# A change to a kernel

A Trainium2 kernel in raw Bass. Each change is traced through the code before it is run; then its result is given, and at the end why.

## The inputs

From the reference program:

~~~python
kernel_name = 'mk_xattn_ffn_d2_seqx_r8_28faa9'
~~~

The reference program's inputs, by name, type and shape:

~~~text
x: float32 [4, 512, 128]
ctx_1024: float32 [4, 77, 128]
mask_BxSxS2_ik0: int32 [4, 512, 77]
L0_xattn_fm_w: float32 [8, 8]
L0_xattn_fm_b: float32 [8]
L0_xattn_fc_w: float32 [128, 256]
L0_xattn_fc_b: float32 [128]
L0_ffn_gate_W: float32 [128, 8]
L0_ffn_W1: float32 [8, 128, 64]
L0_ffn_b1: float32 [8, 64]
L0_ffn_W2: float32 [8, 64, 128]
L0_ffn_b2: float32 [8, 128]
L0_ffn_Ws1: float32 [128, 64]
L0_ffn_bs1: float32 [64]
L0_ffn_Ws2: float32 [64, 128]
L0_ffn_bs2: float32 [128]
L0_ffn_route_scale: float32 []
L1_xattn_Wq: float32 [128, 128]
L1_xattn_bq: float32 [128]
L1_xattn_Wk: float32 [128, 128]
L1_xattn_bk: float32 [128]
L1_xattn_Wv: float32 [128, 128]
L1_xattn_bv: float32 [128]
L1_xattn_Wo: float32 [128, 128]
L1_xattn_bo: float32 [128]
L1_ffn_gate_w: float32 [8, 128]
L1_ffn_gate_up_w: float32 [8, 1024, 128]
L1_ffn_down_w: float32 [8, 128, 512]
~~~

## The kernel

This version passes the check below. Parts that the changes do not touch are left out, as marked.

~~~python
from contextlib import ExitStack
import concourse.bass as bass
from concourse import mybir
F32 = mybir.dt.float32
F32R = mybir.dt.float32r
BF16 = mybir.dt.bfloat16
I32 = mybir.dt.int32
ALU = mybir.AluOpType
ACT = mybir.ActivationFunctionType
AX = mybir.AxisListType
P = 128
NB, SEQ, D = 4, 512, 128
NI = SEQ // P
KEYS = 77
# ... lines 15 to 18 left out
E0, H0 = 8, 64
E1, F1 = 8, 512
WR = 3
NT = NB * NI
CH = 2
ROWS = NT * P
NBLK = CH * NT + E1 - 1
EPS = 1e-5
BIG = 3.0e38
SCALE = float(D) ** -0.5
UNROLL = 4
LOOP0 = 4
LOOP1 = LOOP0 + (NBLK - 1 - LOOP0) // UNROLL * UNROLL
# ... lines 32 to 38 stand in the diff
UNIT_GROUPS = ((0, 3), (3, 4), (4, 6), (6, 8))
def chunks_of_step(m):
    c = m - LAG
# ... lines 42 to 48 stand in the diff
    first = c * P // KEYS
    last = (c * P + chunk_rows(c) - 1) // KEYS
    return first, last + 1
def two_layer_kernel(nc, A, out):
    with ExitStack() as ctx:
        def sem(name):
            return ctx.enter_context(nc.semaphore(name))
        def sb(name, shape, dt=F32, at=ctx):
            return at.enter_context(nc.sbuf_tensor(name, shape, dt))
        ps = ctx.enter_context(nc.psum_tensor("ps", [P, 8, 512], F32))
        bank = [ps[:, i, :] for i in range(8)]
        x = sb("x", [P, NB, NI, D])
        xb = sb("xb", [P, NB, NI, D])
        xn = sb("xn", [P, NB, NI, D])
        xnT = sb("xnT", [P, NB, SEQ])
# ... lines 64 to 66 left out
        ident = sb("ident", [P, P])
# ... lines 68 to 72 left out
        fcT = sb("fcT", [P, 2, D])
        W1 = sb("W1", [P, E0 * H0])
        Ws1 = sb("Ws1", [P, H0])
        gate0 = sb("gate0", [P, E0])
# ... lines 77 to 84 left out
        gate1 = sb("gate1", [P, E1])
# ... lines 86 to 90 left out
        iota8 = sb("iota8", [P, NT, E0])
        sel = sb("sel", [3 * HEADS, 2, NC * P], BF16)
        selG = sb("selG", [3 * E0, 4, P], BF16)
        r_s = sb("r_s", [P, NT, E0])
        r_a = sb("r_a", [P, NT, E0])
        r_b = sb("r_b", [P, NT, E0])
# ... lines 97 to 102 stand in the diff
        wnat = sb("wnat", [P, 4, D], at=l0)
        wT = sb("wT", [P, 3, D], at=l0)
        bqkv = sb("bqkv", [P, 3], at=l0)
# ... lines 106 to 133 left out
        early.close()
        ex = sb("ex", [P, RING, SEQ], at=l0)
        rec = sb("rec", [P, UNITS, HH], at=l0)
# ... lines 137 to 142 stand in the diff
        prT = sb("prT", [KEYS, 2, SEQ])
        srec = sb("srec", [P, 2, NI])
        upn = sb("upn", [P, WR, 8, D])
        dnn = sb("dnn", [P, WR, F1])
        uphi = sb("uphi", [P, E1 * 2 * F1], F32R)
        uplo = sb("uplo", [P, E1 * 2 * F1], F32R)
        dnT = sb("dnT", [P, E1 * F1])
# ... lines 150 to 154 left out
        before = sb("before", [P, E1, E1])
# ... lines 156 to 171 left out
        m_pe = sb("m_pe", [P, CH, NT, E1])
        m_k = sb("m_k", [1, NBLK, E1])
        m_kf = sb("m_kf", [1, NBLK])
        blk_e = sb("blk_e", [1, NBLK], I32)
        m_pack = sb("m_pack", [1, NBLK])
        blk_es = sb("blk_es", [1, NBLK], I32)
        inv = sb("inv", [P, 2, NBLK])
# ... lines 179 to 209 stand in the diff
        ld_x = [load_sem(f"x{b}") for b in range(NB)]
        ld_ctx, ld_fm, ld_w, ld_small, ld_mask = (load_sem(n) for n in ("ctx", "fm", "w", "small", "mask"))
# ... lines 212 to 214 left out
        pool_ident, pool_const, pool_mask, pool_ind, pool_kb = (sem("pool_" + n) for n in ("ident", "const", "mask", "ind", "kb"))
        pool_xb, pool_var, pool_rstd, pool_q = (sem("pool_" + n) for n in ("xb", "var", "rstd", "q"))
# ... lines 217 to 221 left out
        dve_mv, dve_xn, pe_xT, xT_ready = sem("dve_mv"), sem("dve_xn"), sem("pe_xT"), sem("act_xT")
        pe_z, act_qhi, act_q, dve_q = sem("pe_z"), sem("act_qhi"), sem("act_q"), sem("dve_q")
        pe_max, dve_max, dve_nm, pe_nmT, act_nmT = (sem(n) for n in ("pe_max", "dve_max", "dve_nm", "pe_nmT", "act_nmT"))
        pe_sc, act_ex, pe_av, dve_on, pe_onT, act_onT, pe_fc = (
            sem(n) for n in ("pe_sc", "act_ex", "pe_av", "dve_on", "pe_onT", "act_onT", "pe_fc"))
        dve_x = sem("dve_x")
        pe_lg, act_lg, dve_g, pe_gT, dve_gT, pe_G, pe_h, act_h, dve_hg, pe_y = (
            sem(n) for n in ("pe_lg", "act_lg", "dve_g", "pe_gT", "dve_gT", "pe_G", "pe_h", "act_h", "dve_hg", "pe_y"))
        pe_s1, dve_s1, act_s1, pe_pT, act_pT, pe_o1 = (sem(n) for n in ("pe_s1", "dve_s1", "act_s1", "pe_pT", "act_pT", "pe_o1"))
        pe_upT, act_upT, dve_upT = sem("pe_upT"), sem("act_upT"), sem("dve_upT")
# ... lines 232 to 253 left out
        def _(sp):
# ... lines 255 to 267 left out
            sp.dma_start(W1[:, :].rearrange("d (e h) -> d e h", e=E0), A["L0_ffn_W1"].rearrange("e d h -> d e h")).then_inc(ld_small, 16)
            sp.dma_start(Ws1[:, :], A["L0_ffn_Ws1"]).then_inc(ld_small, 16)
            sp.dma_start(gate0[:, :], A["L0_ffn_gate_W"]).then_inc(ld_small, 16)
# ... lines 271 to 275 left out
            for t in range(3):
                sp.dma_start(b2[E0 * t:E0 * t + E0, :], A["L0_ffn_b2"]).then_inc(ld_small, 16)
# ... lines 278 to 280 left out
            sp.wait_ge(pe_fc, NB)
            sp.wait_ge(dve_on, len(UNIT_GROUPS) * NB)
            sp.wait_ge(act_onT, NB * NI)
# ... lines 284 to 289 left out
            for b in range(NB):
                sp.wait_ge(dve_xn, (3 * NB + b + 1) * NI)
                sp.dma_start(xn_dram[b * SEQ:(b + 1) * SEQ, :].rearrange("(i p) d -> p i d", p=P), xn[:, b, :, :]).then_inc(xn_stored, 16)
# ... lines 293 to 305 left out
        def wide(ap, *shape):
            return ap.to_broadcast(list(shape))
        @block.gpsimd
        def _(g):
# ... lines 310 to 355 left out
            for b in range(NB):
                for half in range(2):
                    if b == half == 0:
                        g.wait_ge(dve_kf, 4)
                    g.tensor_tensor(kblo[:, b, half, :].bitcast(F32R).rearrange("p (h k) -> p h k", h=HH),
                                    wide(kflo[:, half, b * KEYS:(b + 1) * KEYS].bitcast(F32).unsqueeze(1), P, HH, KEYS),
                                    wide(maskK[:, :].unsqueeze(2), P, HH, KEYS), ALU.mult).then_inc(pool_kb, 1)
# ... lines 363 to 411 left out
            def scatter(k):
                g.wait_ge(dve_y1, k + 1)
                g.indirect_dma_start(y_dram, bass.IndirectOffsetOnAxis(ap=dst_row[:, k:k + 1], axis=0),
                                     yb[:, k % 2, :], None).then_inc(scattered[k % 2], 16)
# ... lines 416 to 424 left out
        def _(v):
            link = [0]
            def step(ins):
                link[0] += 1
                ins.then_inc(dve_link, 1)
            def settle():
                v.wait_ge(dve_link, link[0])
            def layernorm_stats(b):
                for i in range(NI):
                    step(v.bn_stats(stats[:, b, i, :], x[:, b, i, :]))
                settle()
                for i in range(NI):
                    ins = v.bn_aggr(mv[:, b, i, :], stats[:, b, i, :])
                    if i < NI - 1:
                        step(ins)
                settle()
                ins.then_inc(dve_mv, 1)
            def layernorm_apply(k, b):
                v.wait_ge(pool_rstd, k * NB + b + 1)
# ... lines 444 to 469 stand in the diff
                settle()
                step(v.tensor_tensor(m[:, 0, t], m[:, 0, t], m[:, 5, t], ALU.mult))
                step(v.tensor_tensor(m[:, 2, t], m[:, 2, t], m[:, 5, t], ALU.mult))
                settle()
            v.wait_ge(ld_fm, 16 * N_FM)
            v.tensor_copy(fmrep[:, :, :], wide(fm[:, 0:HD].unsqueeze(1), HD, HEADS, HD)).then_inc(dve_c, 1)
# ... lines 476 to 481 left out
            for half in range(2):
                for s in range(2):
                    v.tensor_tensor(Wz[:, half, :, s, :], wide(fmT[:, 0:HD].unsqueeze(1), P, HH, HD),
                                    wide(mask16[:, s, half * HH:half * HH + HH].unsqueeze(2), P, HH, HD),
                                    ALU.mult).then_inc(dve_Wz, 1)
# ... lines 487 to 498 left out
            for b in range(NB):
                for half in range(2):
                    v.tensor_tensor(kbhi[:, b, half, :].rearrange("p (h k) -> p h k", h=HH),
                                    wide(kfhi[:, half, b * KEYS:(b + 1) * KEYS].bitcast(F32).unsqueeze(1), P, HH, KEYS),
                                    wide(maskK[:, :].unsqueeze(2), P, HH, KEYS), ALU.mult).then_inc(dve_kb, 1)
# ... lines 504 to 511 left out
            def max_of(b, j):
                i, half = divmod(j, 2)
                v.wait_ge(pe_max, b * 2 * NI + j + 1)
                v.tensor_reduce(mx[:, b % 2, i, half * HH:half * HH + HH].rearrange("p (a h) -> p a h", a=2),
                                ps[:, 4:6, 0:HK // 2].rearrange("p a (h k) -> p a h k", h=HH // 2),
                                AX.X, ALU.max).then_inc(dve_max, 1)
            def negate_max(b):
                v.wait_ge(dve_max, (b + 1) * 2 * NI)
# ... lines 520 to 528 left out
                v.tensor_tensor(nm[:, b % 2, :, 2, :], r, nm[:, b % 2, :, 1, :], ALU.subtract).then_inc(dve_nm, 1)
            def normalise(b, groups):
                v.wait_ge(pe_av, NJ * (b + 1))
                if b >= 1:
                    v.wait_ge(pe_onT, NI * b)
                for u0, u1 in groups:
                    av = bank[AV_BANKS[u0 // 3]][:, (u0 % 3) * UNIT:(u0 % 3 + u1 - u0) * UNIT]\
                        .rearrange("p (u h f) -> p u h f", u=u1 - u0, h=HH)
                    step(v.reciprocal(rec[:, u0:u1, :], av[:, :, :, FD]))
                    settle()
                    half, i = divmod(u0, NI)
# ... lines 540 to 547 stand in the diff
                step(v.reciprocal(r_s[:, t, :], r_s[:, t, :]))
# ... lines 549 to 555 stand in the diff
                step(v.tensor_tensor(g3r[:, t, :], r_o1[:, t, :], r_o2[:, t, :], ALU.add))
                settle()
                step(v.tensor_copy(g3[:, t, 0, :], g3r[:, t, :]))
                settle()
                step(v.tensor_tensor(g3r[:, t, :], g3r[:, t, :], g3[:, t, 0, :], ALU.subtract))
                settle()
# ... lines 562 to 567 stand in the diff
            for m in range(STEPS):
                b, j = divmod(m, NJ)
                if b >= 1 and j in (1, 2):
                    normalise(b - 1, UNIT_GROUPS[2 * j - 2:2 * j])
                if b + 1 < NB and j < 2 * NI:
# ... lines 573 to 594 stand in the diff
                        n = 4 * b + c
                        v.wait_ge(act_h, 5 * b + c + 1)
# ... lines 597 to 603 stand in the diff
                    v.tensor_tensor(x[:, b - 1, :, :].rearrange("p i d -> p (i d)"), bank[5 + (b - 1) % 2],
                                    xb[:, b - 1, :, :].rearrange("p i d -> p (i d)"), ALU.add).then_inc(dve_x, 1)
                    v.wait_ge(dve_x, NB + b)
                    layernorm_stats(b - 1)
# ... lines 608 to 614 stand in the diff
                s = sc[:, b % 2]
                step(v.tensor_tensor(s, bank[4 + b % 2][:, 0:NI * KEYS].rearrange("p (i k) -> p i k", i=NI),
                                     maskb[:, b, :].rearrange("p (i k) -> p i k", i=NI), ALU.add))
                settle()
                step(v.tensor_reduce(scm[:, b % 2, :], s, AX.X, ALU.max))
# ... lines 620 to 632 stand in the diff
                settle()
                v.wait_ge(pool_xb, 2 * NB + b + 1)
                for t in range(NI):
                    ins = v.scalar_tensor_tensor(out=x[:, b, t, :], in0=o[:, t // 2, t % 2, 0:D], scalar=srec[:, b % 2, t:t + 1],
                                                 in1=xb[:, b, t, :], op0=ALU.mult, op1=ALU.add)
                    if t < NI - 1:
                        step(ins)
                ins.then_inc(dve_x, 1)
# ... lines 641 to 656 stand in the diff
            step(v.tensor_copy(wgt[:, 0, :], r_m[:, 0, :]))
            step(v.tensor_copy(wgt[:, 1, :], r_m[:, 2, :]))
# ... lines 659 to 713 left out
            q, u, row, t0, t1 = inv[:, 0, :], inv[:, 1, :], row_f[:, 0, :], row_f[:, 1, :], row_f[:, 2, :]
# ... lines 715 to 723 left out
            v.tensor_copy(dst_row[:, :], t1).then_inc(dve_idx, 1)
            def split_xg(k, s):
                v.wait_ge(pe_xg, k + 1)
                v.tensor_copy(xghi[:, s, :], bank[7][:, 0:P]).then_inc(dve_xg, 1)
                v.wait_ge(dve_xg, 2 * k + 1)
                v.tensor_tensor(xglo[:, s, :], bank[7][:, 0:P], xghi[:, s, :].bitcast(F32), ALU.subtract).then_inc(dve_xg, 1)
            def gate_up(k, s, first=False):
# ... lines 731 to 733 left out
                v.tensor_tensor(hh[:, s, :], gl[:, s, :], bank[2 + s], ALU.mult).then_inc(dve_h, 1)
            def copy_y(k, s, first=False):
# ... lines 736 to 738 left out
                v.tensor_copy(yb[:, s, :], bank[6][:, 0:D]).then_inc(dve_y1, 1)
# ... lines 740 to 770 left out
        def _(s):
            def copy_xT(k, b, src):
                s.wait_ge(pe_xT, k * NB + b + 1)
                s.activation(xnT[:, b, :], src, ACT.Copy).then_inc(xT_ready, 1)
            for half in range(2):
                s.wait_ge(pe_kz, half + 1)
                s.wait_ge(dve_fmT, 1)
                s.activation(kf[:, half, :], bank[2 + half][:, 0:NB * KEYS], ACT.Exp, bias=fmT[:, HD:HD + 1]).then_inc(act_kf, 1)
            for b in range(NB):
                copy_xT(0, b, bank[4 + b % 2])
                for half in range(2):
# ... lines 782 to 785 left out
                    s.activation(qhi[:, b, half, :], bank[half], ACT.Exp, bias=fmT[:, HD:HD + 1]).then_inc(act_qhi, 1)
                    s.activation(qf[:, half, :], bank[half], ACT.Exp, bias=fmT[:, HD:HD + 1]).then_inc(act_q, 1)
                if b == 0:
                    s.wait_ge(pe_wT, 2)
                    s.activation(wT[:, :, :].rearrange("p n d -> p (n d)"), bank[2][:, 0:3 * D], ACT.Copy).then_inc(act_wT, 1)
                    s.activation(fcT[:, :, :].rearrange("p n d -> p (n d)"), bank[3][:, 0:2 * D], ACT.Copy).then_inc(act_wT, 1)
                    s.activation(gate1[:, :], bank[3][:, 2 * D:2 * D + E1], ACT.Copy).then_inc(act_wT, 1)
# ... lines 793 to 797 left out
                elif b == 2:
                    s.wait_ge(pe_ak, 2)
                    s.activation(keyA[:, :], bank[2][:, 0:NB * KEYS], ACT.Copy).then_inc(act_ak, 1)
                    s.activation(keyc[:, :], bank[3][0:1, 0:NB * KEYS], ACT.Copy).then_inc(act_ak, 1)
                else:
                    s.wait_ge(pe_ak, 3)
                    s.activation(Vo[:, :, 0:D], bank[2][0:KEYS, :].rearrange("k (b d) -> k b d", b=NB), ACT.Copy).then_inc(act_ak, 1)
            for n in range(2 * NB):
# ... lines 806 to 808 left out
                for c0, c1, bk in ((0, 4, 2 - 2 * (n % 2)), (4, NC, 3 - 2 * (n % 2))):
                    rows = chunk_rows(c1 - 1)
                    s.activation(Vx[0:rows, n, c0:c1, :, 0:FD],
                                 bank[bk][0:rows, 0:(c1 - c0) * P].rearrange("r (c h f) -> r c h f", h=HH, f=FD),
                                 ACT.Copy).then_inc(act_vx, 1)
# ... lines 814 to 822 stand in the diff
                b, j = divmod(m, NJ)
                if b < NB:
                    rows = chunk_rows(j % NC)
                    s.wait_ge(pe_sc, m + 1)
# ... lines 827 to 841 stand in the diff
            for b in range(NB):
                for c in range(5):
                    n = 5 * b + c
                    s.wait_ge(pe_h, n + 1)
                    if c < 4:
# ... lines 847 to 849 left out
                        s.activation(hraw[:, m % 2, :], bank[1 + n % 2], ACT.Gelu, bias=b1[:, c:c + 1]).then_inc(act_h, 1)
                    else:
# ... lines 852 to 865 stand in the diff
                    cols = slice((2 * e + c) * SEQ, (2 * e + c + 1) * SEQ)
# ... lines 867 to 882 stand in the diff
                if not first:
                    s.wait_ge(dve_h, k - 1)
                s.activation(gl[:, s_, :], bank[s_], ACT.Gelu).then_inc(act_gl, 1)
            def copy_hT(k, s_, first=False):
# ... lines 887 to 889 left out
                s.activation(hhT[:, s_, :, :].rearrange("p c t -> p (c t)"), bank[4], ACT.Copy).then_inc(act_hT, 1)
# ... lines 891 to 903 left out
        def _(pe):
            def mm(out_, lhsT, rhs, start=True, stop=True):
                return pe.matmul(out_, lhsT, rhs, start=start, stop=stop, skip_group_check=True)
            def transpose_xn(k, b, dst):
                for i in range(NI):
                    pe.wait_ge(dve_xn, (k * NB + b) * NI + i + 1)
                    ins = pe.transpose(dst[:, i * P:(i + 1) * P], xn[:, b, i, :], ident[:, :])
                ins.then_inc(pe_xT, 1)
# ... lines 912 to 920 left out
            mm(bank[1][:, HD:HD + 1], isgn[:, :, :, :].rearrange("e h s d -> e (h s d)"), fm[:, HD:HD + 1]).then_inc(pe_fm, 1)
            pe.wait_ge(dve_ctxT, 1)
            pe.wait_ge(dve_Wz, 4)
            for half in range(2):
                mm(bank[2 + half][:, 0:NB * KEYS], Wz[:, half].rearrange("p h s d -> p (h s d)"), ctxT[:, :]).then_inc(pe_kz, 1)
            def fold(b):
                if b == 0:
# ... lines 928 to 934 left out
                    pe.transpose(bank[3][:, 2 * D:2 * D + E1], gate1n[:, :], ident[0:E1, 0:E1]).then_inc(pe_wT, 1)
                elif b == 1:
                    pe.wait_ge(act_wT, 3)
                    for n in range(2):
                        mm(bank[2 + n][:, 0:NB * KEYS], wT[:, n, :], ctxT[:, :]).then_inc(pe_kv, 1)
                elif b == 2:
                    pe.wait_ge(act_kv, 2)
                    mm(bank[2][:, 0:NB * KEYS], wnat[:, 0, :], KT[:, :]).then_inc(pe_ak, 1)
                    mm(bank[3][0:1, 0:NB * KEYS], bqkv[:, 0:1], KT[:, :]).then_inc(pe_ak, 1)
# ... lines 944 to 948 left out
            for b in range(NB):
                if b >= 2:
                    pe.wait_ge(xT_ready, b - 1)
                transpose_xn(0, b, bank[4 + b % 2])
                pe.wait_ge(xT_ready, b + 1)
                for half in range(2):
# ... lines 955 to 957 left out
                    mm(bank[half], Wz[:, half].rearrange("p h s d -> p (h s d)"), xnT[:, b, :]).then_inc(pe_z, 1)
# ... lines 959 to 965 left out
            def max_job(b, j):
                i, half = divmod(j, 2)
                n = b * 2 * NI + j
                if n >= 1:
                    pe.wait_ge(dve_max, n)
# ... lines 971 to 974 left out
            def turn_nm(b):
                pe.wait_ge(dve_nm, b + 1)
                if b >= 2:
                    pe.wait_ge(dve_x, b - 1)
# ... lines 979 to 982 left out
            def score_job(m):
# ... lines 984 to 986 left out
                cols = slice(c * P, c * P + rows)
                o = bank[1 + m % 2][0:rows, :]
                if j == 0:
                    pe.wait_ge(act_nmT, b + 1)
                if m >= 2:
                    pe.wait_ge(act_ex, m - 1)
                mm(o, sel[:, half, cols], nmT[:, b % 2, :], True, False)
# ... lines 994 to 1007 stand in the diff
                rows = chunk_rows(c)
                h0, h1 = chunk_heads(c)
                pe.wait_ge(act_ex, n + 1)
                for i in range(NI):
                    u = half * NI + i
                    if c == 0 and u in (0, 3, 6) and b >= 1:
                        pe.wait_ge(dve_on, len(UNIT_GROUPS) * (b - 1) + {0: 1, 3: 3, 6: 4}[u])
# ... lines 1015 to 1039 left out
            for m in range(STEPS):
                b, j = divmod(m, NJ)
                for n in chunks_of_step(m):
                    value_job(n)
                if b < NB:
# ... lines 1045 to 1089 stand in the diff
                        n = 5 * b + c
                        if n >= 2:
                            pe.wait_ge(act_h, n - 1)
                        if c < 4:
                            mm(bank[1 + n % 2], W1[:, c * P:(c + 1) * P], xnT[:, b, :]).then_inc(pe_h, 1)
                            m = 4 * b + c
                            if c == 0:
                                pe.wait_ge(dve_gT, b + 1)
                            if m >= 2:
                                pe.wait_ge(dve_hg, m - 1)
# ... lines 1100 to 1109 stand in the diff
                    pe.wait_ge(act_h, 5 * b)
                    if p >= 2:
                        pe.wait_ge(dve_x, NB + p - 1)
                    for i in range(NI):
                        o = bank[5 + p % 2][:, i * D:(i + 1) * D]
                        tok = slice(i * P, (i + 1) * P)
                        for c in range(4):
                            mm(o, hg[:, p % 2, c, tok], W2[:, c, :], c == 0, False)
                        mm(o, hs[:, p % 2, tok], Ws2[:, :], False, False)
# ... lines 1119 to 1128 stand in the diff
                for i in range(NI):
                    o = bank[4 + b % 2][:, i * KEYS:(i + 1) * KEYS]
                    mm(o, xnT[:, b, i * P:(i + 1) * P], keyA[:, b * KEYS:(b + 1) * KEYS], True, False)
                    ins = mm(o, ones_row[:, :], keyc[:, b * KEYS:(b + 1) * KEYS], False, True)
                ins.then_inc(pe_s1, 1)
# ... lines 1134 to 1139 stand in the diff
                            pe.wait_ge(act_upT, 3 * e)
                        else:
                            pe.wait_ge(dve_upT, 2 * (e - 1) + c + 1)
                    for j in range(4):
# ... lines 1144 to 1169 stand in the diff
                for t in range(NI):
                    pair, i = divmod(t, 2)
# ... lines 1172 to 1179 stand in the diff
            pe.wait_ge(dve_cnt, 1)
            rank = bank[6][:, 0:(NT + 1) * E1]
            mm(rank, lower[:, :], cnt[:, :, :].rearrange("p t e -> p (t e)"), True, False)
            for t in range(NT):
                left = NT - t
                ins = mm(rank[:, (t + 1) * E1:].rearrange("p (t e) -> p t e", e=E1), onesb[:, :],
# ... lines 1186 to 1192 stand in the diff
            ins.then_inc(pe_inv, 1)
            def turn_xg(k, s, first=False):
                pe.wait_ge(gathered[s], 8 * k - 8 * s + 16)
                if not first:
                    pe.wait_ge(dve_xg, 2 * k)
                pe.transpose(bank[7][:, 0:P], xg[:, s, :], ident[:, :]).then_inc(pe_xg, 1)
            def expert(k):
                return pe.value_load(blk_e[0:1, bass.ds(k, 1)], min_val=0, max_val=E1 - 1)
            def up(k, s, e, first=False):
# ... lines 1202 to 1204 left out
                for a in range(2):
                    o = bank[2 * a + s]
                    cols = bass.ds(e * (2 * F1) + a * F1, F1)
# ... lines 1208 to 1230 left out
            pe.wait_ge(dve_upT, 2 * E1)
# ... lines 1232 to 1249 left out
            last = NBLK - 1
# ... lines 1251 to 1278 left out
~~~

## The check

Each version is built for the chip and then run in the instruction-level simulator with its race detector on. The run must end, and the outputs must be finite and agree with the reference within bounds. A version can fail by a data race, a semaphore race, a deadlock, NaN or inf, wrong values, a read of memory that it has not written, or a refusal by the build. The simulator fills memory that was never written with NaN and refuses most reads of bytes that still belong to an earlier tile. The race detector takes semaphore waits and drains, with what follows from them, as order. Queue order serves between TensorE's matmuls and transposes, except in the row-tile case below; on another engine it does not order a compute instruction's write after an earlier compute instruction's read, whatever the distance. It also counts as data races, when nothing orders them, two engines on one PSUM bank and 32-partition quadrant, reads included; two matmuls from different row tiles of one tiling mode into one bank and quadrant; and two Pool instructions in which different Q7 cores both read or both write the same 16 partitions, the cores being counted from each operand's start partition. A wait on an engine's compute instruction covers its earlier compute instructions. Most reads of SBUF or PSUM bytes last written under another tensor's name are refused, padding included.

## Change 1, to the kernel above

~~~diff
--- before.py
+++ after.py
@@ -32,7 +32,7 @@
 NJ = 2 * NC
 LAG = 2
 RING = 5
-STEPS = NB * NJ + 7
+STEPS = NB * NJ + LAG
 UNITS = 2 * NI
 UNIT = HH * (FD + 1)
 AV_BANKS = (3, 6, 7)
@@ -42,7 +42,7 @@
     if not 0 < c < NB * NJ or c % NJ == 0:
         return []
     return [c - 1, c] if c % NJ == 1 else [c]
-EARLY = NB - 1
+EARLY = 2
 def chunk_rows(c):
     return min(P, HK - c * P)
 def chunk_heads(c):
@@ -97,6 +97,8 @@
         r_o1 = sb("r_o1", [P, NT, E0])
         r_o2 = sb("r_o2", [P, NT, E0])
         r_m = sb("r_m", [P, 6, NT])
+        g3 = sb("g3", [P, NT, 3, E0], BF16)
+        g3r = sb("g3r", [P, NT, E0])
         l0 = ExitStack()
         ctx_tok = sb("ctx_tok", [KEYS, NB, D], at=l0)
         ctxT = sb("ctxT", [P, NB * KEYS], at=l0)
@@ -137,6 +139,25 @@
         on = sb("on", [P, NI, HEADS * FD], at=l0)
         onT = sb("onT", [P, NI, 2, P], at=l0)
         l0.close()
+        mlp = ExitStack()
+        hraw = sb("hraw", [P, 2, SEQ], at=mlp)
+        hg = sb("hg", [P, 2, 4, SEQ], at=mlp)
+        hs = sb("hs", [H0, 2, SEQ], at=mlp)
+        gT3 = sb("gT3", [3 * E0, NB, SEQ], BF16, at=mlp)
+        mlp.close()
+        slots = ExitStack()
+        r_hot = sb("r_hot", [P, CH * NT, P], BF16, at=slots)
+        b_hot = sb("b_hot", [P, CH * NT, NBLK], BF16, at=slots)
+        b_val = sb("b_val", [P, CH * NT, 2, NBLK], BF16, at=slots)
+        slots.close()
+        yc = sb("yc", [P, 2, CH, NI, D])
+        gl = sb("gl", [P, 2, F1])
+        hh = sb("hh", [P, 2, F1])
+        hhT = sb("hhT", [P, 2, 4, P])
+        xg = sb("xg", [P, 2, D])
+        xghi = sb("xghi", [P, 2, P], F32R)
+        xglo = sb("xglo", [P, 2, P], F32R)
+        yb = sb("yb", [P, 2, D])
         sc = sb("sc", [P, 2, NI, KEYS])
         scm = sb("scm", [P, 2, NI])
         pr = sb("pr", [P, NB, NI, KEYS])
@@ -179,31 +200,9 @@
         row_f = sb("row_f", [P, 3, NBLK])
         src_row = sb("src_row", [P, NBLK], I32)
         dst_row = sb("dst_row", [P, NBLK], I32)
-        mlp = ExitStack()
-        hraw = sb("hraw", [P, 2, SEQ], at=mlp)
-        hg = sb("hg", [P, 2, 4, SEQ], at=mlp)
-        hs = sb("hs", [H0, 2, SEQ], at=mlp)
-        g3 = sb("g3", [P, NT, 3, E0], BF16, at=mlp)
-        g3r = sb("g3r", [P, NT, E0], at=mlp)
-        gT3 = sb("gT3", [3 * E0, NB, SEQ], BF16, at=mlp)
-        mlp.close()
-        slots = ExitStack()
-        r_hot = sb("r_hot", [P, CH * NT, P], BF16, at=slots)
-        b_hot = sb("b_hot", [P, CH * NT, NBLK], BF16, at=slots)
-        b_val = sb("b_val", [P, CH * NT, 2, NBLK], BF16, at=slots)
-        slots.close()
-        yc = sb("yc", [P, 2, CH, NI, D])
-        gl = sb("gl", [P, 2, F1])
-        hh = sb("hh", [P, 2, F1])
-        hhT = sb("hhT", [P, 2, 4, P])
-        xg = sb("xg", [P, 2, D])
-        xghi = sb("xghi", [P, 2, P], F32R)
-        xglo = sb("xglo", [P, 2, P], F32R)
-        yb = sb("yb", [P, 2, D])
         xn_dram = nc.dram_tensor("xn_dram", (ROWS, D), F32, kind="Internal").ap()
         y_dram = nc.dram_tensor("y_dram", (CH * ROWS + NBLK * P, D), F32, kind="Internal").ap()
         UPT = (2, 3, 0)
-        XT1 = (1, 2, 4, 7)
         n_ld = [0]
         def load_sem(name):
             return sem("ld_" + name)
@@ -444,26 +443,28 @@
                 for i in range(NI):
                     v.tensor_scalar(xn[:, b, i, :], x[:, b, i, :], mv[:, b, i, 0:1], rstd[:, b, i:i + 1],
                                     ALU.subtract, ALU.mult).then_inc(dve_xn, 1)
-            def route(t0=0, t1=NT):
-                m, n, t = r_m, t1 - t0, slice(t0, t1)
+            def first_best(t0, t1, src, best, onehot_):
+                t, n = slice(t0, t1), t1 - t0
                 def w(i):
-                    return wide(m[:, i, t].unsqueeze(2), P, n, E0)
-                def first_best(src, best, onehot_):
-                    step(v.tensor_reduce(m[:, best, t], src[:, t, :], AX.X, ALU.max))
-                    settle()
-                    step(v.tensor_tensor(r_b[:, t, :], src[:, t, :], w(best), ALU.is_equal))
-                    settle()
-                    step(v.tensor_tensor(r_b[:, t, :], r_b[:, t, :], iota8[:, t, :], ALU.mult))
-                    settle()
-                    step(v.tensor_reduce(m[:, best + 1, t], r_b[:, t, :], AX.X, ALU.max))
-                    settle()
-                    step(v.tensor_tensor(onehot_[:, t, :], r_b[:, t, :], w(best + 1), ALU.is_equal))
-                    settle()
-                first_best(r_s, 0, r_o1)
+                    return wide(r_m[:, i, t].unsqueeze(2), P, n, E0)
+                step(v.tensor_reduce(r_m[:, best, t], src[:, t, :], AX.X, ALU.max))
+                settle()
+                step(v.tensor_tensor(r_b[:, t, :], src[:, t, :], w(best), ALU.is_equal))
+                settle()
+                step(v.tensor_tensor(r_b[:, t, :], r_b[:, t, :], iota8[:, t, :], ALU.mult))
+                settle()
+                step(v.tensor_reduce(r_m[:, best + 1, t], r_b[:, t, :], AX.X, ALU.max))
+                settle()
+                step(v.tensor_tensor(onehot_[:, t, :], r_b[:, t, :], w(best + 1), ALU.is_equal))
+                settle()
+            def second_best(t0, t1):
+                t = slice(t0, t1)
                 step(v.scalar_tensor_tensor(out=r_a[:, t, :], in0=r_o1[:, t, :], scalar=-BIG, in1=r_s[:, t, :],
                                             op0=ALU.mult, op1=ALU.add))
                 settle()
-                first_best(r_a, 2, r_o2)
+                first_best(t0, t1, r_a, 2, r_o2)
+            def best_weights(t0, t1):
+                m, t = r_m, slice(t0, t1)
                 step(v.tensor_tensor(m[:, 4, t], m[:, 0, t], m[:, 2, t], ALU.add))
                 settle()
                 step(v.reciprocal(m[:, 5, t], m[:, 4, t]))
@@ -540,8 +541,8 @@
                     v.tensor_tensor(on[:, i:i + u1 - u0, half * HH * FD:(half + 1) * HH * FD].rearrange("p u (h f) -> p u h f", h=HH),
                                     av[:, :, :, 0:FD], wide(rec[:, u0:u1, :].unsqueeze(3), P, u1 - u0, HH, FD),
                                     ALU.mult).then_inc(dve_on, 1)
-            def gates(part, t0, t1):
-                t, n = slice(t0, t1), t1 - t0
+            def gate_scores(part, t0, t1):
+                t = slice(t0, t1)
                 v.wait_ge(act_lg, part + 1)
                 step(v.tensor_scalar(r_s[:, t, :], r_s[:, t, :], 1.0, None, ALU.add))
                 settle()
@@ -549,7 +550,8 @@
                 settle()
                 step(v.tensor_scalar(r_s[:, t, :], r_s[:, t, :], route_scale[:, 0:1], None, ALU.mult))
                 settle()
-                route(t0, t1)
+            def gate_parts(t0, t1):
+                t, n = slice(t0, t1), t1 - t0
                 step(v.tensor_tensor(r_o1[:, t, :], r_o1[:, t, :], wide(r_m[:, 0, t].unsqueeze(2), P, n, E0), ALU.mult))
                 step(v.tensor_tensor(r_o2[:, t, :], r_o2[:, t, :], wide(r_m[:, 2, t].unsqueeze(2), P, n, E0), ALU.mult))
                 settle()
@@ -562,6 +564,13 @@
                 step(v.tensor_copy(g3[:, t, 1, :], g3r[:, t, :]))
                 settle()
                 v.tensor_tensor(g3[:, t, 2, :], g3r[:, t, :], g3[:, t, 1, :], ALU.subtract).then_inc(dve_g, 1)
+            def attention_out(b):
+                v.wait_ge(pe_fc, b + 1)
+                v.wait_ge(pool_xb, b + 1)
+                v.tensor_tensor(x[:, b, :, :].rearrange("p i d -> p (i d)"), bank[0],
+                                xb[:, b, :, :].rearrange("p i d -> p (i d)"), ALU.add).then_inc(dve_x, 1)
+                v.wait_ge(dve_x, b + 1)
+                layernorm_stats(b)
             for j in range(2 * NI):
                 max_of(0, j)
             negate_max(0)
@@ -573,22 +582,29 @@
                     max_of(b + 1, j)
                 if b + 1 < NB and j == 2 * NI - 1:
                     negate_max(b + 1)
-                if b == NB and j == 3:
-                    gates(0, 0, EARLY * NI)
+                if b >= 2:
+                    tiles = ((b - 2) * NI, (b - 1) * NI)
+                    if j == 3 and b < NB:
+                        gate_scores(b - 2, *tiles)
+                    if j == 4 and b < NB:
+                        first_best(*tiles, r_s, 0, r_o1)
+                    if j == 5 and b < NB:
+                        second_best(*tiles)
+                    if j == 8 and b < NB:
+                        best_weights(*tiles)
+                    if j == 9 and b < NB:
+                        gate_parts(*tiles)
                 if b >= 1 and j == 6:
-                    v.wait_ge(pe_fc, b)
-                    v.wait_ge(pool_xb, b)
-                    v.tensor_tensor(x[:, b - 1, :, :].rearrange("p i d -> p (i d)"), bank[0],
-                                    xb[:, b - 1, :, :].rearrange("p i d -> p (i d)"), ALU.add).then_inc(dve_x, 1)
-                    v.wait_ge(dve_x, b)
-                    layernorm_stats(b - 1)
+                    attention_out(b - 1)
                 if b >= 1 and j == 8:
                     layernorm_apply(1, b - 1)
-            layernorm_apply(1, NB - 1)
+            normalise(NB - 1, UNIT_GROUPS[2:])
             for b in range(NB + 1):
+                if b == 1:
+                    layernorm_apply(1, NB - 1)
                 if b < NB:
                     v.wait_ge(pe_gT, b + 1)
-                    v.tensor_copy(gT3[:, b, :], bank[0].bitcast(BF16)[0:3 * E0, 0:SEQ]).then_inc(dve_gT, 1)
+                    v.tensor_copy(gT3[:, b, :], bank[7].bitcast(BF16)[0:3 * E0, 0:SEQ]).then_inc(dve_gT, 1)
                     if b >= 2:
                         v.wait_ge(pe_y, b - 1)
                     for c in range(4):
@@ -597,7 +613,14 @@
                         v.wait_ge(pe_G, n + 1)
                         v.tensor_tensor(hg[:, b % 2, c, :], hraw[:, n % 2, :], bank[3 + n % 2], ALU.mult).then_inc(dve_hg, 1)
                     if b == 0:
-                        gates(1, EARLY * NI, NT)
+                        attention_out(NB - 1)
+                    if b == 1:
+                        tiles = (EARLY * NI, NT)
+                        gate_scores(EARLY, *tiles)
+                        first_best(*tiles, r_s, 0, r_o1)
+                        second_best(*tiles)
+                        best_weights(*tiles)
+                        gate_parts(*tiles)
                 if b >= 1:
                     v.wait_ge(pe_y, b)
                     v.wait_ge(pool_xb, NB + b)
@@ -608,7 +631,7 @@
                 if b >= 2:
                     layernorm_apply(2, b - 2)
             layernorm_apply(2, NB - 1)
-            for b in range(NB):
+            def softmax_shift(b):
                 v.wait_ge(pe_s1, b + 1)
                 if b >= 2:
                     v.wait_ge(act_s1, b - 1)
@@ -620,13 +643,13 @@
                 settle()
                 v.scalar_tensor_tensor(out=s, in0=wide(scm[:, b % 2, :].unsqueeze(2), P, NI, KEYS), scalar=-BIG / 2,
                                        in1=s, op0=ALU.max, op1=ALU.subtract).then_inc(dve_s1, 1)
-            for b in range(NB):
-                for e in (2 * b, 2 * b + 1):
-                    for c in range(2):
-                        n = 2 * e + c
-                        cols = slice(n * SEQ, (n + 1) * SEQ)
-                        v.wait_ge(act_upT, 3 * e + c + 1)
-                        v.tensor_tensor(uplo[:, cols], bank[UPT[c]], uphi[:, cols].bitcast(F32), ALU.subtract).then_inc(dve_upT, 1)
+            def low_weights(e):
+                for c in range(2):
+                    n = 2 * e + c
+                    cols = slice(n * SEQ, (n + 1) * SEQ)
+                    v.wait_ge(act_upT, 3 * e + c + 1)
+                    v.tensor_tensor(uplo[:, cols], bank[UPT[c]], uphi[:, cols].bitcast(F32), ALU.subtract).then_inc(dve_upT, 1)
+            def attention1_out(b):
                 v.wait_ge(pe_o1, b + 1)
                 o = ps[:, 6:8, 0:2 * (D + 1)].rearrange("p a (i d) -> p a i d", i=2)
                 step(v.reciprocal(srec[:, b % 2, :].rearrange("p (a i) -> p a i", a=2), o[:, :, :, D]))
@@ -641,16 +664,28 @@
                 settle()
                 v.wait_ge(dve_x, 2 * NB + b + 1)
                 layernorm_stats(b)
+            for b in range(NB):
+                softmax_shift(b)
+                if b < 2:
+                    low_weights(b)
+            for b in range(NB):
+                if b < NB - 1:
+                    low_weights(2 * b + 2)
                 if b >= 1:
                     layernorm_apply(3, b - 1)
+                attention1_out(b)
+                if b < NB - 1:
+                    low_weights(2 * b + 3)
             layernorm_apply(3, NB - 1)
-            v.wait_ge(pe_lg, 3)
+            v.wait_ge(pe_lg, EARLY + 2)
             lg = bank[4][:, 0:NT * E1].rearrange("p (i e) -> p i e", i=NT)
             step(v.tensor_reduce(r_m[:, 0, :], lg, AX.X, ALU.max))
             settle()
             v.tensor_tensor(r_a[:, :, :], lg, wide(r_m[:, 0, :].unsqueeze(2), P, NT, E1), ALU.subtract).then_inc(dve_g, 1)
-            v.wait_ge(act_lg, 3)
-            route()
+            v.wait_ge(act_lg, EARLY + 2)
+            first_best(0, NT, r_s, 0, r_o1)
+            second_best(0, NT)
+            best_weights(0, NT)
             v.tensor_tensor(cnt[:, 0:NT, :], r_o1[:, :, :], r_o2[:, :, :], ALU.add).then_inc(dve_cnt, 1)
             step(v.tensor_copy(onehot[:, 0, :, :], r_o1[:, :, :]))
             step(v.tensor_copy(onehot[:, 1, :, :], r_o2[:, :, :]))
@@ -814,9 +849,13 @@
             def copy_nmT(b):
                 s.wait_ge(pe_nmT, b + 1)
                 s.activation(nmT[:, b % 2, :], bank[0].bitcast(BF16)[0:3 * HEADS, 0:SEQ], ACT.Copy).then_inc(act_nmT, 1)
+            def copy_onT(b, pair):
+                s.wait_ge(pe_onT, b * NI + 2 * pair + 2)
+                s.activation(onT[:, 2 * pair:2 * pair + 2, :, :].rearrange("p i a t -> p (i a t)"),
+                             bank[0], ACT.Copy).then_inc(act_onT, 2)
             def gate_exp(part, t0, t1):
                 s.wait_ge(pe_lg, part + 1)
-                s.activation(r_s[:, t0:t1, :], bank[7][:, t0 * E0:t1 * E0].rearrange("p (i e) -> p i e", i=t1 - t0),
+                s.activation(r_s[:, t0:t1, :], bank[0][:, t0 * E0:t1 * E0].rearrange("p (i e) -> p i e", i=t1 - t0),
                              ACT.Exp, scale=-1.0).then_inc(act_lg, 1)
             copy_nmT(0)
             for m in range(STEPS):
@@ -827,15 +866,12 @@
                     if m >= RING:
                         s.wait_ge(pe_av, m - RING + 1)
                     s.activation(ex[0:rows, m % RING, :], bank[1 + m % 2][0:rows, :], ACT.Exp, scale=SCALE).then_inc(act_ex, 1)
-                if b == NB and j == 2:
-                    for e in range(EARLY):
-                        copy_xT(1, e, bank[XT1[e]])
-                    gate_exp(0, 0, EARLY * NI)
-                if b >= 1 and j in (3, 4):
-                    pair = j - 3
-                    s.wait_ge(pe_onT, (b - 1) * NI + 2 * pair + 2)
-                    s.activation(onT[:, 2 * pair:2 * pair + 2, :, :].rearrange("p i a t -> p (i a t)"),
-                                 bank[0], ACT.Copy).then_inc(act_onT, 2)
+                if 2 <= b < NB and j == 0:
+                    copy_xT(1, b - 2, bank[0])
+                if 2 <= b < NB and j == 2:
+                    gate_exp(b - 2, (b - 2) * NI, (b - 1) * NI)
+                if 1 <= b < NB and j in (3, 4):
+                    copy_onT(b - 1, j - 3)
                 if b + 1 < NB and j == NJ - 1:
                     copy_nmT(b + 1)
             s.wait_ge(ld_small, 16 * N_SMALL)
@@ -852,14 +888,14 @@
                         if b >= 2:
                             s.wait_ge(pe_y, b - 1)
                         s.activation(hs[:, b % 2, :], bank[1 + n % 2][0:H0, :], ACT.Gelu, bias=bs1[:, 0:1]).then_inc(act_h, 1)
-                if b == 0:
-                    copy_xT(1, NB - 1, bank[XT1[NB - 1]])
-                    gate_exp(1, EARLY * NI, NT)
+                    if b == 0 and c in (1, 2):
+                        copy_onT(NB - 1, c - 1)
+                    if b == 1 and c in (0, 1):
+                        copy_xT(1, EARLY + c, bank[0])
+                    if b == 1 and c == 2:
+                        gate_exp(EARLY, EARLY * NI, NT)
             for b in range(NB):
                 copy_xT(2, b, bank[b])
-            for b in range(NB):
-                s.wait_ge(dve_s1, b + 1)
-                s.activation(pr[:, b], sc[:, b % 2], ACT.Exp, scale=-SCALE).then_inc(act_s1, 1)
             def copy_weights(e):
                 for c in range(3):
                     s.wait_ge(pe_upT, 3 * e + c + 1)
@@ -867,16 +903,23 @@
                     dst = uphi[:, cols] if c < 2 else dnT[:, e * F1:(e + 1) * F1]
                     s.activation(dst, bank[UPT[c]], ACT.Copy).then_inc(act_upT, 1)
             for b in range(NB):
-                copy_weights(2 * b)
+                s.wait_ge(dve_s1, b + 1)
+                s.activation(pr[:, b], sc[:, b % 2], ACT.Exp, scale=-SCALE).then_inc(act_s1, 1)
+                if b < 2:
+                    copy_weights(b)
+            for b in range(NB):
                 s.wait_ge(pe_pT, b + 1)
                 if b >= 2:
                     s.wait_ge(pe_o1, b - 1)
                 s.activation(prT[:, b % 2, :], bank[1][0:KEYS, :], ACT.Copy).then_inc(act_pT, 1)
-                copy_weights(2 * b + 1)
+                if b < NB - 1:
+                    copy_weights(2 * b + 2)
                 if b >= 1:
                     copy_xT(3, b - 1, bank[5])
+                if b < NB - 1:
+                    copy_weights(2 * b + 3)
             copy_xT(3, NB - 1, bank[5])
-            s.wait_ge(dve_g, 3)
+            s.wait_ge(dve_g, EARLY + 2)
             s.activation(r_s[:, :, :], r_a[:, :, :], ACT.Exp).then_inc(act_lg, 1)
             def gelu(k, s_, first=False):
                 s.wait_ge(pe_up, k + 1)
@@ -994,14 +1037,35 @@
                 mm(o, kbhi[:, b, half, cols], qhi[:, b, half, :], False, False)
                 mm(o, kblo[:, b, half, cols], qhi[:, b, half, :], False, False)
                 mm(o, kbhi[:, b, half, cols], qlo[:, b, half, :], False, True).then_inc(pe_sc, 1)
-            def gate_logits(b):
+            def gate_logits(b, last):
                 pe.wait_ge(ld_small, 16 * N_SMALL)
                 pe.wait_ge(xT_ready, NB + b + 1)
                 for i in range(NI):
                     at = (b * NI + i) * E0
-                    ins = mm(bank[7][:, at:at + E0], xnT[:, b, i * P:(i + 1) * P], gate0[:, :])
-                if b in (EARLY - 1, NB - 1):
+                    ins = mm(bank[0][:, at:at + E0], xnT[:, b, i * P:(i + 1) * P], gate0[:, :])
+                if last:
                     ins.then_inc(pe_lg, 1)
+            def turn_on(b, pair):
+                pe.wait_ge(dve_on, len(UNIT_GROUPS) * (b + 1))
+                if pair == 1:
+                    pe.wait_ge(act_onT, b * NI + 2)
+                elif 1 <= b < NB - 1:
+                    pe.wait_ge(act_lg, b)
+                else:
+                    pe.wait_ge(act_nmT, min(b + 2, NB))
+                    if b >= 1:
+                        pe.wait_ge(dve_x, b)
+                for i in range(2):
+                    for a in range(2):
+                        at = (2 * i + a) * P
+                        ins = pe.transpose(bank[0][:, at:at + P], on[:, 2 * pair + i, a * P:(a + 1) * P], ident[:, :])
+                ins.then_inc(pe_onT, 2)
+            def project(b):
+                pe.wait_ge(act_onT, (b + 1) * NI)
+                for i in range(NI):
+                    for a in range(2):
+                        ins = mm(bank[0][:, i * D:(i + 1) * D], onT[:, i, a, :], fcT[:, a, :], a == 0, a == 1)
+                ins.then_inc(pe_fc, 1)
             def value_job(n):
                 b, j = divmod(n, NJ)
                 half, c = divmod(j, NC)
@@ -1045,45 +1109,28 @@
                     score_job(m)
                 if b + 1 < NB and j < 2 * NI:
                     max_job(b + 1, j)
-                if b == NB and j == 2:
-                    pe.wait_ge(act_ex, NB * NJ)
-                    pe.wait_ge(dve_max, NB * 2 * NI)
-                    for e in range(EARLY):
-                        transpose_xn(1, e, bank[XT1[e]])
-                    pe.wait_ge(dve_on, len(UNIT_GROUPS) * NB)
-                    for e in range(EARLY):
-                        gate_logits(e)
-                if b >= 1 and j in (3, 4):
-                    pe.wait_ge(dve_on, len(UNIT_GROUPS) * b)
-                    if j == 3:
-                        pe.wait_ge(act_nmT, min(b + 1, NB))
-                        if b >= 2:
-                            pe.wait_ge(dve_x, b - 1)
-                    else:
-                        pe.wait_ge(act_onT, (b - 1) * NI + 2)
-                    for i in range(2):
-                        for a in range(2):
-                            at = (2 * i + a) * P
-                            ins = pe.transpose(bank[0][:, at:at + P], on[:, 2 * (j - 3) + i, a * P:(a + 1) * P], ident[:, :])
-                    ins.then_inc(pe_onT, 2)
-                if b >= 1 and j == 5:
-                    pe.wait_ge(act_onT, b * NI)
-                    for i in range(NI):
-                        for a in range(2):
-                            ins = mm(bank[0][:, i * D:(i + 1) * D], onT[:, i, a, :], fcT[:, a, :], a == 0, a == 1)
-                    ins.then_inc(pe_fc, 1)
+                if 2 <= b < NB and j == 0:
+                    pe.wait_ge(act_nmT, b + 1)
+                    transpose_xn(1, b - 2, bank[0])
+                if 2 <= b < NB and j == 2:
+                    gate_logits(b - 2, True)
+                if 1 <= b < NB and j in (3, 4):
+                    turn_on(b - 1, j - 3)
+                if 1 <= b < NB and j == 5:
+                    project(b - 1)
                 if b + 1 < NB and j == NJ - 1:
                     turn_nm(b + 1)
             pe.wait_ge(pool_mask, 3)
             for b in range(NB + 1):
                 if b < NB:
-                    pe.wait_ge(dve_g, 1 if b < EARLY else 2)
+                    pe.wait_ge(dve_g, min(b, EARLY) + 1)
                     if b == 0:
-                        pe.wait_ge(dve_x, NB)
+                        pe.wait_ge(dve_on, len(UNIT_GROUPS) * NB)
+                        pe.wait_ge(act_ex, NB * NJ)
                     else:
                         pe.wait_ge(dve_gT, b)
                     for i in range(NI):
-                        ins = pe.transpose(bank[0].bitcast(BF16)[0:3 * E0, i * P:(i + 1) * P],
+                        ins = pe.transpose(bank[7].bitcast(BF16)[0:3 * E0, i * P:(i + 1) * P],
                                            g3[:, b * NI + i].rearrange("p a e -> p (a e)"), identb[:, :])
                     ins.then_inc(pe_gT, 1)
                     for c in range(5):
@@ -1100,10 +1147,17 @@
                             mm(bank[3 + m % 2], selG[:, c, :], gT3[:, b, :]).then_inc(pe_G, 1)
                         else:
                             mm(bank[1 + n % 2][0:H0, :], Ws1[:, :], xnT[:, b, :]).then_inc(pe_h, 1)
-                if b == 0:
-                    pe.wait_ge(act_lg, 1)
-                    transpose_xn(1, NB - 1, bank[XT1[NB - 1]])
-                    gate_logits(NB - 1)
+                        if b == 0 and c in (1, 2):
+                            turn_on(NB - 1, c - 1)
+                        if b == 0 and c == 3:
+                            project(NB - 1)
+                        if b == 1 and c in (0, 1):
+                            pe.wait_ge(dve_x, NB)
+                            pe.wait_ge(xT_ready, NB + EARLY + c)
+                            transpose_xn(1, EARLY + c, bank[0])
+                        if b == 1 and c == 2:
+                            for e in range(EARLY, NB):
+                                gate_logits(e, e == NB - 1)
                 if b >= 1:
                     p = b - 1
                     pe.wait_ge(dve_hg, 4 * b)
@@ -1119,10 +1173,7 @@
                         for t in range(3):
                             ins = mm(o, gT3[:, p, tok], b2s[:, t, :], False, t == 2)
                     ins.then_inc(pe_y, 1)
-            pe.wait_ge(dve_x, 2 * NB)
-            for b in range(NB):
-                transpose_xn(2, b, bank[b])
-            for b in range(NB):
+            def scores1(b):
                 pe.wait_ge(xT_ready, 2 * NB + b + 1)
                 if b >= 2:
                     pe.wait_ge(dve_s1, b - 1)
@@ -1134,6 +1185,8 @@
             def turn_weights(e):
                 pe.wait_ge(ld_up[e], 16)
                 pe.wait_ge(ld_dn[e], 16)
+                if e == 0:
+                    pe.wait_ge(xT_ready, 3 * NB)
                 for c in range(3):
                     if e >= 1:
                         if c == 2:
@@ -1144,26 +1197,14 @@
                         src = upn[:, e % WR, 4 * c + j, :] if c < 2 else dnn[:, e % WR, j * P:(j + 1) * P]
                         ins = pe.transpose(bank[UPT[c]][:, j * P:(j + 1) * P], src, ident[:, :])
                     ins.then_inc(pe_upT, 1)
-            def expert_logits(b):
-                if b >= 1:
-                    pe.wait_ge(xT_ready, 3 * NB + b)
-                transpose_xn(3, b, bank[5])
-                pe.wait_ge(xT_ready, 3 * NB + b + 1)
-                for i in range(NI):
-                    at = (b * NI + i) * E1
-                    ins = mm(bank[4][:, at:at + E1], xnT[:, b, i * P:(i + 1) * P], gate1[:, :])
-                if b == NB - 1:
-                    ins.then_inc(pe_lg, 1)
-            pe.wait_ge(dve_s1, NB)
-            for b in range(NB):
-                turn_weights(2 * b)
+            def turn_probs(b):
                 pe.wait_ge(act_s1, b + 1)
                 if b >= 1:
                     pe.wait_ge(act_pT, b)
                 for i in range(NI):
                     ins = pe.transpose(bank[1][0:KEYS, i * P:(i + 1) * P], pr[:, b, i, :], ident[:, :])
                 ins.then_inc(pe_pT, 1)
-                turn_weights(2 * b + 1)
+            def values1(b):
                 pe.wait_ge(act_pT, b + 1)
                 if b >= 1:
                     pe.wait_ge(dve_x, 2 * NB + b)
@@ -1172,8 +1213,37 @@
                     ins = mm(bank[6 + pair][:, i * (D + 1):(i + 1) * (D + 1)],
                              prT[:, b % 2, t * P:(t + 1) * P], Vo[:, b, :])
                 ins.then_inc(pe_o1, 1)
+            def turn_xn3(b):
+                if b >= 1:
+                    pe.wait_ge(xT_ready, 3 * NB + b)
+                transpose_xn(3, b, bank[5])
+            def expert_logits(b):
+                pe.wait_ge(xT_ready, 3 * NB + b + 1)
+                for i in range(NI):
+                    at = (b * NI + i) * E1
+                    ins = mm(bank[4][:, at:at + E1], xnT[:, b, i * P:(i + 1) * P], gate1[:, :])
+                if b == NB - 1:
+                    ins.then_inc(pe_lg, 1)
+            pe.wait_ge(dve_x, 2 * NB)
+            for b in range(NB):
+                transpose_xn(2, b, bank[b])
+            for b in range(NB):
+                scores1(b)
+                if b < 2:
+                    turn_weights(b)
+            pe.wait_ge(dve_s1, NB)
+            for b in range(NB):
+                turn_probs(b)
+                if b < NB - 1:
+                    turn_weights(2 * b + 2)
+                values1(b)
+                if b >= 1:
+                    turn_xn3(b - 1)
+                if b < NB - 1:
+                    turn_weights(2 * b + 3)
                 if b >= 1:
                     expert_logits(b - 1)
+            turn_xn3(NB - 1)
             expert_logits(NB - 1)
             pe.wait_ge(dve_x, 3 * NB)
             pe.wait_ge(pool_mask, 4)
@@ -1186,7 +1256,7 @@
                          wide(cnt[:, t:t + 1, :], P, left, E1), False, t == NT - 1)
             ins.then_inc(pe_rank, 1)
             pe.wait_ge(dve_hot, 1)
-            pe.wait_ge(act_lg, 3)
+            pe.wait_ge(act_lg, EARLY + 2)
             for n in range(CH * NT):
                 ins = mm(bank[7][:, 0:2 * NBLK], r_hot[:, n, :], b_val[:, n, :, :].rearrange("p a k -> p (a k)"),
                          n == 0, n == CH * NT - 1)
~~~

### Trace

1. Hunks in order.
- `STEPS` becomes `NB*NJ + LAG`; `EARLY` becomes 2.
- `g3`, `g3r` move into persistent space ahead of `l0`.
- `mlp`, `slots` and the `yc`..`yb` group move to directly after `l0.close()`; `XT1` goes.
- DVE: `route` splits into `first_best`, `second_best`, `best_weights`; `gates` into `gate_scores`, `gate_parts`; `attention_out` is named. Gate work for batch b-2 runs inside step group b. The last `normalise`, `attention_out` and `layernorm_apply(1, 3)` move. `gT3` comes from bank 7.
- DVE layer 1: `softmax_shift`, `low_weights`, `attention1_out` are reordered; `dve_g`, `act_lg`, `pe_lg` finals become `EARLY + 2`.
- ACT: `copy_onT`, bank 0 gate reads, `copy_xT(1, ..)` from bank 0, weight copies reordered.
- PE: gate logits and xn transposes in bank 0, `turn_on`/`project` for batch 3 inside the MLP, gT in bank 7, weight turns reordered.

2. Does the shorter loop lose a value job? HK = 616, so NC = 5, NJ = 10, STEPS = 42. At m=41, c=39 and `[39]` is returned. At m=23, c=21 returns [20, 21]. All 40 chunks run. DVE at m=41 (b=4, j=1) runs `normalise(3, groups 0..1)`, and `normalise(NB - 1, UNIT_GROUPS[2:])` follows, so `dve_on` reaches 16. It waits `pe_av` 40, given at PE's m=41, and `pe_onT` 12, given in b=3. Nothing is lost.

3. Bank 0 in a middle group, b=2. `turn_nm(2)` waited `dve_x` 1, so `attention_out(0)` has read. At j=0 PE has `act_nmT` 3 before `transpose_xn(1, 0, bank[0])`. Its xn comes from `layernorm_apply(1, 0)` at b=1, j=8. ACT copies on `pe_xT` 5. At j=2 `gate_logits(0)` waits `xT_ready` 5, so it writes after the copy. `pe_lg` 1 leads to `gate_exp` and `act_lg` 1. At j=3 `turn_on(1, 0)` takes the branch `pe.wait_ge(act_lg, b)` = 1. The read is finished before the overwrite. Pair 1 waits `act_onT` 6, `project` waits 8, DVE reads on `pe_fc` 2, and `turn_nm(3)` waits `dve_x` 2. Batch 0 has `act_nmT` 2 instead, and group b=3 repeats with `act_lg` 2. Bank 0 holds.

4. Could this group block? DVE at j=1 needs `pe_av` 20, given by PE at m=21 before its `max_job`. ACT's exponentials need `pe_av` m-4, given by earlier PE steps. `gate_scores(0)` at j=3 needs `act_lg` 1, whose PE source at m=22 needs `dve_max` only from DVE's j=1. The waits point backwards, so no cycle appears.

5. Are gate operands ready this early? `gate_logits` waits the full `ld_small`, and DVE inherits it through `act_lg`. Writers of `route_scale` and `iota8` are in left-out lines. DVE has already taken `pool_rstd` 5 and `pool_xb` 1, which cover earlier Pool work, but the exact writer position is not printed.

6. DVE hazards among split pieces: each part ends in `settle()` except `gate_parts`, whose last instruction touches only its own `g3`/`g3r` tiles. Later batches use disjoint tiles. `r_s` is rewritten by ACT only after `dve_g` 4.

7. Counts. `dve_g`: 1 and 2 from b=2 and 3, 3 in MLP b=1, 4 from the expert subtract. `act_lg` and `pe_lg` follow 1, 2, 3, 4. PE's `min(b, EARLY) + 1` asks 1, 2, 3, 3. Those agree.

8. MLP start. PE waits `dve_on` 16 and `act_ex` 40, so bank 7, banks 3 and 6, and score banks 1 and 2 have been read. `turn_on(3, 0)` at c=1 waits `act_nmT` 4 and `dve_x` 3, hence bank 0 is free. ACT's `copy_onT(3, 0)` follows its c=1 gelu, giving `act_onT` 14; PE at c=2 asks 14; ACT's c=2 copy gives 16; `project(3)` at c=3 asks 16. DVE then runs `attention_out(3)` on `pe_fc` 4. PE's c=4 asks only `act_h` 3. No wait is circular.

9. MLP b=1. DVE first does `layernorm_apply(1, 3)`, whose stats came at b=0. PE c=0: `dve_x` 4, `xT_ready` 6 (4 + 2 early copies), transpose batch 2. c=1: `xT_ready` 7, batch 3. c=2: logits after 7 and 8. ACT matches at c=0, 1, 2. DVE's gates come after its four hg products, and y for p=0 needs only `dve_hg` 4 and `act_h` 5. PE's `dve_g` 3 wait at b=2 is therefore met.

10. Aliasing is the largest risk. `hraw` 4096, `hg` 16384, `hs` 4096, `gT3` 4096 total 28672 bytes at the start of old `l0` space. `gT3` is first written after `pe_gT` 1, which follows `dve_on` 16 and `act_ex` 40 and every score and value matmul; `hraw` waits `pe_h`, later still on PE. Still alive are only `on` and `onT`, until `project(3)`. They were allocated after `ex` (10240) and after the unprinted `l0` tensors. The score operands `kbhi`/`kblo` alone take 39424 bytes at 4*2*616*4 each, and `qhi` 16384. If they sit in `l0` below `ex`, `on` lies past 28672. Their placement is in left-out lines; the printed lines show no overlap.

11. `upn` shifts by 32768 to about 44 KiB, clear of the `mlp` bytes. Its load follows `pe_fc` 4, `dve_on` 16 and `act_onT` 16, which end all `l0` uses. `g3` (768) and `g3r` (512) are now separate from `l0`, as their attention-time writes require. The later group was already bounded by `yc`..`yb` at 32768, so growth is 1280 bytes. The total cannot be formed.

12. Layer 1. `turn_weights(0)` uses banks 2, 3, 0 after `xT_ready` 12, so the xn copies are out. `turn_weights(1)` waits `dve_upT` 1 and 2; DVE's `low_weights(0)` follows `softmax_shift(0)`, and ACT's `copy_weights(0)` follows exp 0. Middle, b=1: DVE order is low(4), apply(3,0), out(1), low(5); ACT: prT, weights 4, xT(3,0), weights 5; PE: probs 1, turn 4, values 1, xn3(0), turn 5, logits 0. Turn 4 needs `dve_upT` 7 from low(3), which follows out(0) and `pe_o1` 1. `values1(1)` needs `dve_x` 9, also given. Last, b=3: no weights, then `turn_xn3(2)`, logits 2, and batch 3 after. Experts 0 to 7 occur once on each engine, in the same order. Bank 5 transposes follow `dve_s1` 4; bank 1 is guarded by `act_pT`.

13. Weighing: the waits and counts agree at first, middle and last trips. What remains is unprinted: the `l0` layout, Pool's constant order and 1280 bytes of space. The riskiest new access is `turn_on(NB - 1, ..)` and the bank 0 reuse around it; `pe.wait_ge(dve_x, b)` and, in the middle groups, `pe.wait_ge(act_lg, b)` close it. The forecast is that the version passes.

Verdict before the run: it passes the check (chance of passing: 82 in 100).

### Result

The version failed with a data race.

~~~text
PsumBankConflict: PSUM bank conflict (core 0): Activation READ(ps) and the earlier PE WRITE(ps) both use PSUM bank 0, partitions 0-31, and nothing orders them: the earlier instruction is PE instruction #651 and engine Activation is only synchronized with PE instructions through #645.
Prior Instruction I-3155 :  PE Matmult out=[dt.float32@ps_set+88:[[4096, 128], [1, 8]]] in=[dt.float32@gate0_set:[[8, 128], [1, 8]], dt.float32@xnT_set+1408:[[2048, 128], [1, 128]]] start_tensor_calc=True stop_tensor_calc=True tile_size=(128, 128) tile_position=(0, 0) 
Current Instruction I-2033 : ACT Activation wait:S[pe_xT]>=8 out=[dt.float32@xnT_set+1536:[[2048, 128], [1, 512]]] in=[dt.float32@ps_set:[[4096, 128], [1, 512]], 0, 1, 0] func=ActivationFunctionType.Copy  update:S[act_xT]++1
Prior Instruction Traceback:
  File
~~~

## Trying a fix

The current instruction is `copy_xT(1, 3, bank[0])`: it waits `pe_xT` 8 and writes `xnT` from 1536, which is 3 * 512. The prior matmul writes bank 0 from column 88 = (2 * 4 + 3) * 8 and reads `xnT` from 1408 = 2 * 512 + 3 * 128, so it belongs to `gate_logits(2, False)`. That call waits only `xT_ready` 4 + 2 + 1 = 7, the copy of batch 2. Batch 3's transposes have filled bank 0 meanwhile, and its copy gives count 8, which only `gate_logits(3, True)` awaits. The change set this off by putting both transposes and both logit sets in bank 0; step 9 counts the waits, but not that the first set already overwrites the bank. Count 8 must be awaited before the `EARLY` to `NB` loop. Batches 0 and 1 have one copy and one set each, so their own wait suffices.

~~~diff
--- before.py
+++ after.py
@@ -1157,4 +1157,5 @@
                             transpose_xn(1, EARLY + c, bank[0])
                         if b == 1 and c == 2:
+                            pe.wait_ge(xT_ready, 2 * NB)
                             for e in range(EARLY, NB):
                                 gate_logits(e, e == NB - 1)
~~~

Every late logit matmul now follows the copy of batch 3 out of bank 0. ACT makes that copy after its GELU at b=1, c=1, whose matmul PE has already issued, and PE awaited count 8 one call later anyway, so no new cycle arises. No space or semaphore count moves. The remaining risk is a second fault hidden behind this stop: the reordered layer 1, whose printed waits agree, or moved tensors that meet left-out lines. Chance of passing: 88 in 100.

The patched version passed the check.

The pass confirms that batch 3's copy had to finish before the first late logit matmul; the patched version was not run on a chip. The wait cures the fault and adds no needless order. The same count could be awaited inside `gate_logits` when `b >= EARLY`. The run does not prove each reordered hunk by itself.

## Why change 1 failed

The check and the Trainium skill's page "PSUM — Partial Sum Buffer" give the rule: a TensorE write and a ScalarE read of one bank and quadrant must be ordered. Before the change, `XT1` sent transposes to banks 1, 2, 4 and 7 and logits to bank 7, where batch 3's own wait ordered both. On a chip the page gives `PSUM_COLLISION` and wrong reads; logits landing first would replace columns 64 to 95 of the transposed batch.

The trace in hindsight. Step 9 failed. It wrote "c=2: logits after 7 and 8. ACT matches at c=0, 1, 2", taking each batch's own count as enough. That count protects the operand `xnT[:, b, ...]`; it does not show that bank 0 is free. The printed lines were enough to see this: two transposes come before the first logits. Step 3 was right for the middle groups, where one transpose precedes one `gate_logits`. Step 13 carried the error into its closing claim.

Step 11's shift of `upn` is also wrong. `yc` to `yb` take 24576 bytes, not 32768, so `upn` starts about 35 KiB in, still clear of the 28672 `mlp` bytes. Its space account is wrong as well: before the change the space after the late tensors was bounded by the old `mlp` group at 29952 bytes (28672 plus 768 and 512), not by `yc` to `yb`, so there the need falls by 4096 bytes. A growth of 1280 bytes applies only to the peak inside `l0`. Neither error bears on the race, and the patched version passes with that layout unchanged.

To carry over. When transposes and later matmuls are moved into one PSUM bank and several transposes are batched first, check the first later matmul that writes the bank, whatever its columns, against the copy of the last transpose, not only against the copy that supplies its own operand.
